# Semaphore ordering of the Vector engine's edge-weight split at the start of the attention scores block

A Trainium2 kernel in raw Bass, reviewed for correctness before it was run.

## The reference

~~~python
import numpy as np
import jax
import jax.numpy as jnp
def _softmax(x, axis=-1):
    return jax.nn.softmax(x, axis=axis)
def _gelu(x):
    return jax.nn.gelu(x, approximate=True)
def _silu(x):
    return jax.nn.silu(x)
def _sigmoid(x):
    return jax.nn.sigmoid(x)
def _layernorm(x, axis=-1, eps=1e-05):
    m = jnp.mean(x, axis=axis, keepdims=True)
    v = jnp.var(x, axis=axis, keepdims=True)
    return (x - m) / jnp.sqrt(v + eps)
def _scatter_add(tgt, idx, src, axis=0):
    return tgt.at[idx].add(src)
def _segment_sum(src, seg, n):
    return jax.ops.segment_sum(src, seg, n)
kernel_name = 'mk_gnn_resnorm_d2_gnn_r64_321876'
def setup_inputs(seed: int=0):
    np.random.seed(seed)
    _w = jnp.asarray
    def _rec_inputs():
        import jax
        import jax.numpy as jnp
        _gk = jax.random.key(seed)
        x = -0.000202 + 1 * jax.random.normal(jax.random.fold_in(_gk, 1), (50000, 128), jnp.float32)
        src = jax.random.randint(jax.random.fold_in(_gk, 2), (25000,), 0, 50000, jnp.int32)
        dst = jnp.minimum((50000 * jax.random.uniform(jax.random.fold_in(_gk, 3), (25000,)) ** 2.0).astype(jnp.int32), 49999)
        _o = jnp.argsort(dst, stable=True)
        src = src[_o]
        dst = dst[_o]
        edge_attr_32 = 0.000196303 + 1.00016 * jax.random.normal(jax.random.fold_in(_gk, 11), (25000, 32), jnp.float32)
        return (x, src, dst, edge_attr_32)
    x, src, dst, edge_attr_32 = _rec_inputs()
    def _L0_gnn_setup():
        import jax, jax.numpy as jnp
        import numpy as np
        N_NODES = 50000
        N_EDGES = 12500
        NINP = 128
        D2 = 2 * NINP
        EPS = 1e-12
        def _l2norm(x):
            n = jnp.sqrt(jnp.sum(x * x, axis=-1, keepdims=True))
            return x / jnp.maximum(n, EPS)
        def _gcn_conv(x, W, b, src, dst, dinv):
            h = x @ W
            norm = dinv[src] * dinv[dst]
            agg = jax.ops.segment_sum(h[src] * norm[:, None], dst, num_segments=x.shape[0])
            agg = agg + (dinv * dinv)[:, None] * h
            return agg + b
        key = jax.random.key(seed)
        ks = jax.random.split(key, 11)
        s1 = 1.0 / np.sqrt(NINP)
        s2 = 1.0 / np.sqrt(D2)
        return {'node_embedding': jax.random.normal(ks[0], (N_NODES, NINP), jnp.float32), 'edge_index': jax.random.randint(ks[1], (2, N_EDGES), 0, N_NODES, dtype=jnp.int64), 'W1': jax.random.normal(ks[2], (NINP, D2), jnp.float32) * s1, 'b1': jnp.zeros((D2,), jnp.float32), 'Wf1': jax.random.normal(ks[3], (D2, D2), jnp.float32) * s2, 'bf1': jnp.zeros((D2,), jnp.float32), 'Wf2': jax.random.normal(ks[4], (D2, D2), jnp.float32) * s2, 'bf2': jnp.zeros((D2,), jnp.float32), 'W2': jax.random.normal(ks[5], (D2, NINP), jnp.float32) * s2, 'b2': jnp.zeros((NINP,), jnp.float32)}
    _L0_gnn_all = _L0_gnn_setup()
    _L0_gnn_in = {k: v for k, v in _L0_gnn_all.items() if k in ('W1', 'b1', 'Wf1', 'bf1', 'Wf2', 'bf2', 'W2', 'b2')}
    del _L0_gnn_all
    def _L1_gnn_setup():
        import jax, jax.numpy as jnp
        import numpy as np
        N, E = (50000, 12500)
        D_IN, HID, H, C, E_DIM = (128, 128, 4, 32, 32)
        key = jax.random.key(seed)
        ks = jax.random.split(key, 16)
        def lin(k, fan_in, fan_out):
            return jax.random.normal(k, (fan_in, fan_out), jnp.float32) / np.sqrt(fan_in)
        return {'x': jax.random.normal(ks[0], (N, D_IN), jnp.float32), 'edge_index': jax.random.randint(ks[1], (2, E), 0, N, jnp.int32), 'edge_attr': jax.random.normal(ks[2], (E, E_DIM), jnp.float32), 'Wq': lin(ks[3], D_IN, HID), 'bq': jnp.zeros((HID,), jnp.float32), 'Wk': lin(ks[4], D_IN, HID), 'bk': jnp.zeros((HID,), jnp.float32), 'Wv': lin(ks[5], D_IN, HID), 'bv': jnp.zeros((HID,), jnp.float32), 'We': lin(ks[6], E_DIM, HID), 'Wskip': lin(ks[7], D_IN, HID), 'bskip': jnp.zeros((HID,), jnp.float32), 'W1': lin(ks[8], HID, HID), 'b1': jnp.zeros((HID,), jnp.float32), 'W2': lin(ks[9], HID, HID), 'b2': jnp.zeros((HID,), jnp.float32)}
    _L1_gnn_all = _L1_gnn_setup()
    _L1_gnn_in = {k: v for k, v in _L1_gnn_all.items() if k in ('Wq', 'bq', 'Wk', 'bk', 'Wv', 'bv', 'We', 'Wskip', 'bskip', 'W1', 'b1', 'W2', 'b2')}
    del _L1_gnn_all
    return {'x': x, 'src': src, 'dst': dst, 'edge_attr_32': edge_attr_32, 'L0_gnn_W1': _L0_gnn_in['W1'], 'L0_gnn_b1': _L0_gnn_in['b1'], 'L0_gnn_Wf1': _L0_gnn_in['Wf1'], 'L0_gnn_bf1': _L0_gnn_in['bf1'], 'L0_gnn_Wf2': _L0_gnn_in['Wf2'], 'L0_gnn_bf2': _L0_gnn_in['bf2'], 'L0_gnn_W2': _L0_gnn_in['W2'], 'L0_gnn_b2': _L0_gnn_in['b2'], 'L1_gnn_Wq': _L1_gnn_in['Wq'], 'L1_gnn_bq': _L1_gnn_in['bq'], 'L1_gnn_Wk': _L1_gnn_in['Wk'], 'L1_gnn_bk': _L1_gnn_in['bk'], 'L1_gnn_Wv': _L1_gnn_in['Wv'], 'L1_gnn_bv': _L1_gnn_in['bv'], 'L1_gnn_We': _L1_gnn_in['We'], 'L1_gnn_Wskip': _L1_gnn_in['Wskip'], 'L1_gnn_bskip': _L1_gnn_in['bskip'], 'L1_gnn_W1': _L1_gnn_in['W1'], 'L1_gnn_b1': _L1_gnn_in['b1'], 'L1_gnn_W2': _L1_gnn_in['W2'], 'L1_gnn_b2': _L1_gnn_in['b2']}
def reference(x, src, dst, edge_attr_32, L0_gnn_W1, L0_gnn_b1, L0_gnn_Wf1, L0_gnn_bf1, L0_gnn_Wf2, L0_gnn_bf2, L0_gnn_W2, L0_gnn_b2, L1_gnn_Wq, L1_gnn_bq, L1_gnn_Wk, L1_gnn_bk, L1_gnn_Wv, L1_gnn_bv, L1_gnn_We, L1_gnn_Wskip, L1_gnn_bskip, L1_gnn_W1, L1_gnn_b1, L1_gnn_W2, L1_gnn_b2):
    import jax
    import jax.numpy as jnp
    def _L0_gnn_ref(node_embedding, edge_index, W1, b1, Wf1, bf1, Wf2, bf2, W2, b2):
        import jax, jax.numpy as jnp
        import numpy as np
        N_NODES = 50000
        N_EDGES = 12500
        NINP = 128
        D2 = 2 * NINP
        EPS = 1e-12
        def _l2norm(x):
            n = jnp.sqrt(jnp.sum(x * x, axis=-1, keepdims=True))
            return x / jnp.maximum(n, EPS)
        def _gcn_conv(x, W, b, src, dst, dinv):
            h = x @ W
            norm = dinv[src] * dinv[dst]
            agg = jax.ops.segment_sum(h[src] * norm[:, None], dst, num_segments=x.shape[0])
            agg = agg + (dinv * dinv)[:, None] * h
            return agg + b
        src, dst = (edge_index[0], edge_index[1])
        n = node_embedding.shape[0]
        deg = jax.ops.segment_sum(jnp.ones(src.shape[0], node_embedding.dtype), dst, num_segments=n) + 1.0
        dinv = jax.lax.rsqrt(deg)
        x = _gcn_conv(node_embedding, W1, b1, src, dst, dinv)
        x = _l2norm(x)
        def f(z):
            z1 = _gcn_conv(z, Wf1, bf1, src, dst, dinv)
            z1 = _l2norm(z1)
            return _gcn_conv(z1, Wf2, bf2, src, dst, dinv) + z
        k1 = f(x)
        k2 = f(x + 0.5 * k1)
        k3 = f(x + 0.5 * k2)
        k4 = f(x + k3)
        x = x + (k1 + 2.0 * k2 + 2.0 * k3 + k4) / 6.0
        return _gcn_conv(x, W2, b2, src, dst, dinv)
    def _L1_gnn_ref(x, edge_index, edge_attr, Wq, bq, Wk, bk, Wv, bv, We, Wskip, bskip, W1, b1, W2, b2):
        import jax, jax.numpy as jnp
        import numpy as np
        N, E = (50000, 12500)
        D_IN, HID, H, C, E_DIM = (128, 128, 4, 32, 32)
        src, dst = (edge_index[0], edge_index[1])
        n = x.shape[0]
        q = (x @ Wq + bq).reshape(n, H, C)
        k = (x @ Wk + bk).reshape(n, H, C)
        v = (x @ Wv + bv).reshape(n, H, C)
        e = (edge_attr @ We).reshape(-1, H, C)
        kj = k[src] + e
        vj = v[src] + e
        alpha = jnp.einsum('ehc,ehc->eh', q[dst], kj) / np.sqrt(C)
        amax = jax.ops.segment_max(alpha, dst, num_segments=n)
        amax = jnp.where(jnp.isfinite(amax), amax, 0.0)
        ex = jnp.exp(alpha - amax[dst])
        denom = jax.ops.segment_sum(ex, dst, num_segments=n)
        alpha = ex / (denom[dst] + 1e-16)
        agg = jax.ops.segment_sum(vj * alpha[:, :, None], dst, num_segments=n)
        out = agg.reshape(n, HID) + (x @ Wskip + bskip)
        h = jax.nn.gelu(out @ W1 + b1, approximate=True)
        h = jax.nn.gelu(h @ W2 + b2, approximate=True)
        return out + h
    edge_index = jnp.stack([src, dst])
    x = _layernorm(x + _L0_gnn_ref(x, edge_index, L0_gnn_W1, L0_gnn_b1, L0_gnn_Wf1, L0_gnn_bf1, L0_gnn_Wf2, L0_gnn_bf2, L0_gnn_W2, L0_gnn_b2), axis=-1)
    x = _layernorm(x + _L1_gnn_ref(x, edge_index, edge_attr_32, L1_gnn_Wq, L1_gnn_bq, L1_gnn_Wk, L1_gnn_bk, L1_gnn_Wv, L1_gnn_bv, L1_gnn_We, L1_gnn_Wskip, L1_gnn_bskip, L1_gnn_W1, L1_gnn_b1, L1_gnn_W2, L1_gnn_b2), axis=-1)
    return x
_drawn_inputs = setup_inputs
def setup_inputs(seed=0):
    import zlib
    import numpy as np
    out = dict(_drawn_inputs(seed))
    spreads = {'L0_gnn_b1': (0.0, 0.364),
     'L0_gnn_bf1': (0.0, 0.1),
     'L0_gnn_bf2': (0.0, 0.1),
     'L0_gnn_b2': (0.0, 0.1),
     'L1_gnn_bq': (0.0, 0.731),
     'L1_gnn_bk': (0.0, 0.8),
     'L1_gnn_bv': (0.0, 0.1),
     'L1_gnn_bskip': (0.0, 0.1),
     'L1_gnn_b1': (0.0, 0.308),
     'L1_gnn_b2': (0.0, 0.1)}
    factors = {}
    for name, (base, spread) in spreads.items():
        noise = np.random.default_rng([zlib.crc32(name.encode()), seed]).standard_normal(out[name].shape)
        drawn = base * np.exp(spread * noise) if base else spread * noise
        out[name] = jnp.asarray(drawn.astype(out[name].dtype))
    for name, factor in factors.items():
        out[name] = (out[name] * factor).astype(out[name].dtype)
    return out
~~~

## The kernel before

This version failed with a data race:

~~~text
RaceCondition: Single-core race (core 0)
READ(a_not_rest) without proper synchronization with prior op WRITE(a_not_rest) which is DVE instruction #14103, but this READ is only synchronized with DVE instructions through #14102.
Prior Instruction I-41880 : DVE TensorScalarPtr wait:S[a_split]>=2 out=[dt.float32@a_not_rest_set:[[1, 128], [1, 1]]] in=[dt.float32@a_is_rest_set:[[1, 128], [1, 1]], -1, 1] op0=AluOpType.mult reverse0=False op1=AluOpType.add reverse1=False apply_transpose=False is_tensor_scalar_addr=False is_scalar_tensor_tensor=False is_tensor_tensor_scan=False negate_second_output=False 
Current Instruction I-41889 : DVE TensorScalarPtr out=[dt.float32@a_w_edge_set:[[384, 98], [1, 384]]] in=[dt.float32@a_w_edge_hi_set:[[384, 98], [1, 384]], dt.float32@a_not_rest_set:[[1, 98], [1, 1]]] op0=AluOpType.mult reverse0=False op1=AluOpType.bypass reverse1=False apply_transpose=False is_tensor_scalar_addr=False is_scalar_tensor_tensor=False is_tensor_tensor_scan=False negate_second_output=False  update:S[a_split]++1
~~~

Parts that the change does not touch are left out, as marked.

~~~python
import concourse.bass as bass
from concourse import mybir
F32 = mybir.dt.float32
F32R = mybir.dt.float32r
BF16 = mybir.dt.bfloat16
I32 = mybir.dt.int32
ALU = mybir.AluOpType
ACT = mybir.ActivationFunctionType
AX = mybir.AxisListType
P = 128
NODES, EDGES = 50000, 25000
D, H2 = 128, 256
HEADS, HC, ED = 4, 32, 32
TE = -(-EDGES // P)
TL = -(-(-(-NODES // P) - TE) // 8) * 8
TN = TE + TL
SLOTS, NPAD = TE * P, TN * P
FILL = NPAD
XW = D + 2
NONE = 1 << 28
L2_EPS, LN_EPS, DEN_EPS = 1e-12, 1e-5, 1e-16
NEG = -3.0e38
RK = (0.5, 0.5, 1.0)
# ... lines 24 to 132 left out
def gnn_kernel(nc, a, out):
    tensors = {}
    def sb(name, shape, dt=F32):
        return nc.alloc_sbuf_tensor(name, list(shape), dt)
    def dram(name, shape, dt=F32):
        return nc.dram_tensor(name, list(shape), dt, kind="Internal").ap()
    class Sems(dict):
        def __missing__(self, name):
            self[name] = nc.alloc_semaphore(name)
            return self[name]
    S = Sems()
# ... lines 144 to 180 left out
    psum = [nc.alloc_psum_tensor(f"bank{i}", [P, 512], F32) for i in range(8)]
# ... lines 182 to 191 left out
def prepare(nc, a, S, counts, m):
# ... lines 193 to 195 left out
    def sb(name, shape, dt=F32):
        return ctx.enter_context(nc.sbuf_tensor(name, list(shape), dt))
    with ctx:
# ... lines 199 to 237 left out
        NV = [0]
# ... lines 239 to 496 left out
def split_weights(nc, a, S, m):
    parts = [("w1", 1, H2, "L0_gnn_W1"), ("wf1", 2, H2, "L0_gnn_Wf1"), ("wf2", 2, H2, "L0_gnn_Wf2"),
             ("w2", 2, D, "L0_gnn_W2")]
    with nc.sbuf_tensor("b_rest", [P, H2], F32) as b_rest:
# ... lines 501 to 551 left out
def local_pass(nc, a, S, counts, m):
    from contextlib import ExitStack
    ctx = ExitStack()
    def sb(name, shape, dt=F32):
        return ctx.enter_context(nc.sbuf_tensor(name, list(shape), dt))
    G, C = 4, 10
    R = 2 * G
    Q = G * C
# ... lines 560 to 874 left out
def coupled_stages(nc, a, S, counts, m):
    from contextlib import ExitStack
    ctx = ExitStack()
    def sb(name, shape, dt=F32):
        t = ctx.enter_context(nc.sbuf_tensor(name, list(shape), dt))
# ... lines 880 to 1084 left out
                dve.wait_ge(S[f"own_in{s}"], ph.ring_at("own_in", j, s))
                if past(j, 2):
                    dve.wait_ge(S["turned"], ph.at("turned", j - 2))
                if first:
                    v.tensor_copy(dinv[:, bass.ds(j * 2, 2)], own[:, s, :, D + 1])
                    v.tensor_copy(m["node_of"][:, bass.ds(j * 2, 2)], own[:, s, :, D])
                    root_deg, least = (m[n][:, bass.ds(j * 2, 2)] for n in ("c_root_deg", "c_least"))
                    v.reciprocal(root_deg, own[:, s, :, D + 1]).then_inc(S["rows_known"], 1)
                    dve.wait_ge(S["rows_known"], ph.at("rows_known", j, 1))
                    v.scalar_tensor_tensor(least, root_deg, L2_EPS ** 2, root_deg, ALU.mult, ALU.mult
                                           ).then_inc(S["rows_known"], 1)
                    for i in range(2):
                        last = v.tensor_scalar(u[:, s % 2, i, 0:D], own[:, s, i, 0:D], own[:, s, i, D + 1:D + 2],
                                               None, ALU.mult)
                    last.then_inc(S["own_scaled"], 1)
                    dve.wait_ge(S["own_scaled"], ph.at("own_scaled", j))
                for i in range(2):
                    last = v.scalar_tensor_tensor(
                        u[:, s % 2, i, 0:win], psum[s % 2][:, i * win:(i + 1) * win],
                        m["lead"][:, bass.ds(j * 2 + i, 1)],
                        u[:, s % 2, i, 0:win] if first else own[:, s, i, :], ALU.mult, ALU.add)
                last.then_inc(S["u_set"], 1)
            def add_rest(j, s):
                dve.wait_ge(S[f"others_in{s}"], ph.ring_at("others_in", j, s))
                count = [0]
                def rest_step(ins):
                    count[0] += 1
                    ins.then_inc(S["rest_set"], 1)
                pr = rest[:, s % 2, :, :]
                if final:
                    rest_step(v.tensor_tensor(pr[:, :, 0:D], zs[0][:, s, :, 0:D],
                                              m["b2"][:].unsqueeze(1).to_broadcast([P, 2, D]), ALU.add))
                elif r == 0:
                    rest_step(v.tensor_scalar(pr, zs[0][:, s, :, :], 1.5, None, ALU.mult))
                elif r < 3:
                    rest_step(v.scalar_tensor_tensor(pr, zs[0][:, s, :, :], RK[r], zs[1][:, s, :, :], ALU.mult, ALU.add))
                else:
                    rest_step(v.tensor_scalar(pr, zs[3][:, s, :, :], -1 / 3, None, ALU.mult))
                    for n, c in enumerate((1 / 3, 2 / 3, 0.5)):
                        dve.wait_ge(S["rest_set"], ph.at("rest_set", j, count[0]))
                        rest_step(v.scalar_tensor_tensor(pr, zs[n][:, s, :, :], c, pr, ALU.mult, ALU.add))
                if end:
                    dve.wait_ge(S["rest_set"], ph.at("rest_set", j, count[0]))
                    for i in range(2):
                        last = v.scalar_tensor_tensor(pr[:, i, :], m[f"bf2_{r}"][:], dinv[:, bass.ds(j * 2 + i, 1)],
                                                      pr[:, i, :], ALU.mult, ALU.add)
                    last.then_inc(S["rest_set"], 1)
            def take(j, s):
                bank, pr = psum[4 + s % 2], rest[:, s % 2, :, :]
                if past(j, 4):
                    dve.wait_ge(S[f"stored{s}"], ph.ring_at("stored", j, s, back=1))
                if normed:
                    dve.wait_ge(S["product"], ph.at("product", j))
                    for i in range(2):
                        last = v.scalar_tensor_tensor(y[:, s, i, :], bank[:, i * H2:(i + 1) * H2],
                                                      dinv[:, bass.ds(j * 2 + i, 1)], m[{"first": "b1", "mid": "bf1"}[kind]][:],
                                                      ALU.mult, ALU.add)
                    last.then_inc(S["taken"], 1)
                    return
                dve.wait_ge(S["rest_set"], ph.at("rest_set", j))
                dve.wait_ge(S["product"], ph.at("product", j))
                by = scale_ if end else dinv
                for i in range(2):
                    last = v.scalar_tensor_tensor(y[:, s, i, 0:wout], bank[:, i * wout:(i + 1) * wout],
                                                  by[:, bass.ds(j * 2 + i, 1)], pr[:, i, 0:wout], ALU.mult, ALU.add)
                last.then_inc(S["taken"], 1)
                if final:
                    dve.wait_ge(S["taken"], ph.at("taken", j))
                    for i in range(2):
                        last = v.bn_stats(m["stats"][:, s, i, :], y[:, s, i, 0:D])
                    last.then_inc(S["chain"], 1)
                    pool_wait(dve, S["chain"], ph.at("chain", j, 1), S["apart"])
                    for i in range(2):
                        last = v.bn_aggr(m["c_mv"][:, s, i, :], m["stats"][:, s, i, :])
                    last.then_inc(S["chain"], 1)
            def clamp(j, s):
                if final:
                    dve.wait_ge(S["chain"], ph.at("chain", j))
                    v.tensor_scalar(ss[:, s, :], m["c_mv"][:, s, :, 1], LN_EPS, None, ALU.add
                                    ).then_inc(S["clamped"], 1)
                else:
                    dve.wait_ge(S["squared"], ph.at("squared", j))
                    if first:
                        dve.wait_ge(S["rows_known"], ph.at("rows_known", j))
                    v.tensor_tensor(ss[:, s, :], ss[:, s, :], m["c_least"][:, bass.ds(j * 2, 2)], ALU.max
                                    ).then_inc(S["clamped"], 1)
            def normalise(j, s):
                dve.wait_ge(S["inverted"], ph.at("inverted", j))
                for i in range(2):
                    last = v.tensor_scalar(y[:, s, i, 0:D], y[:, s, i, 0:D], m["c_mv"][:, s, i, 0:1],
                                           inv[:, s, i:i + 1], ALU.subtract, ALU.mult)
                last.then_inc(S["done"], 1)
            steps = [(0, carry_on(0)), (1, add_own), (0, carry_on(1)), (4, take)]
            if not normed:
                steps.insert(1, (4, add_rest))
            if rooted:
                steps.insert(len(steps) - 1, (5, clamp))
            if final:
                steps.append((ready, normalise))
            skewed(dve, pairs, steps)
def attention(nc, a, S, counts, m):
    from contextlib import ExitStack
    ctx = ExitStack()
    def sb(name, shape, dt=F32):
        t = ctx.enter_context(nc.sbuf_tensor(name, list(shape), dt))
        m[name] = t
        return t
    with ctx:
        sb("alpha", [P, TE, HEADS])
        sb("w_kvq", [P, 3 * D])
        sb("w_skip", [P, D])
        sb("w_up", [P, D])
        sb("w_down", [P, D])
        sb("b_skip", [P, 1])
        sb("b_up", [P, 1])
        sb("b_down", [P, 1])
        sb("neg_half", [P, 2])
        scores(nc, a, S, counts, m)
        shares_beside_far(nc, a, S, counts, m)
        finish_coupled(nc, S, counts, m)
def scores(nc, a, S, counts, m):
    from contextlib import ExitStack
    ctx = ExitStack()
    def sb(name, shape, dt=F32):
        return ctx.enter_context(nc.sbuf_tensor(name, list(shape), dt))
    pairs = TE // 2
    v, psum, ident = nc.vector, m["psum"], m["ident"]
    ph = counts.phase(pairs, {"gathered*": 64, "own_in*": 48, "turned": 1, "copied": 1,
                              "product": 1, "query": 1, "values": 1, "weighed": 1, "alpha": 1, "stored*": 16,
                              "low": 1, "edge_high": 1, "edge_low": 1})
    def past(j, n):
        return not isinstance(j, int) or j >= n
    with ctx:
        rows = sb("a_rows", [P, 4, 4, D])
        K = 3 * ED + 2
        edge = sb("a_edge", [3 * ED, 4, 2 * P])
        edge_parts = sb("a_edge_parts", [K, 4, 2 * P], F32R)
        w_edge = sb("a_w_edge", [K, 3 * D])
        w_edge_hi = sb("a_w_edge_hi", [K, 3 * D], F32R)
        w_edge_lo = sb("a_w_edge_lo", [K, 3 * D])
        w_edge_parts = sb("a_w_edge_parts", [K, 3 * D], F32R)
        w_hi = sb("a_w_hi", [P, 3 * D], F32R)
        w_lo = sb("a_w_lo", [P, 3 * D], F32R)
        is_rest = sb("a_is_rest", [P, 1])
        not_rest = sb("a_not_rest", [P, 1])
        x_hi = sb("a_x_hi", [P, 2, 4 * P], F32R)
        x_lo = sb("a_x_lo", [P, 2, 4 * P], F32R)
        query = sb("a_q", [P, 2, 2, D])
        values = sb("a_v", [P, 4, 2, D])
        weighed = sb("a_w", [P, 2, 2, D])
        al = sb("a_al", [P, 4, 2, HEADS])
        with nc.Block() as block:
            @block.sync
            def _(sp):
                for n, key in enumerate(("Wk", "Wv", "Wq")):
                    sp.dma_start(m["w_kvq"][:, n * D:(n + 1) * D], a["L1_gnn_" + key]).then_inc(S["a_weights"], 16)
                sp.wait_ge(S["a_zeros"], 1)
                for n in range(2):
                    for part in range(3):
                        sp.dma_start(w_edge[part * ED:(part + 1) * ED, n * D:(n + 1) * D], a["L1_gnn_We"]
                                     ).then_inc(S["a_weights"], 16)
                for n, key in enumerate(("bk", "bv", "bq")):
                    sp.dma_start(w_edge[3 * ED:K, n * D:(n + 1) * D], a["L1_gnn_" + key].partition_broadcast(2)
                                 ).then_inc(S["a_weights"], 16)
                for name, key in (("w_skip", "Wskip"), ("w_up", "W1"), ("w_down", "W2")):
                    sp.dma_start(m[name][:], a["L1_gnn_" + key]).then_inc(S["a_weights"], 16)
                for name, key in (("b_skip", "bskip"), ("b_up", "b1"), ("b_down", "b2")):
                    sp.dma_start(m[name][:], a["L1_gnn_" + key].unsqueeze(1)).then_inc(S["a_weights"], 16)
                def load(j, s):
                    if past(j, 4):
                        sp.wait_ge(S["edge_low"], ph.at("edge_low", j - 4))
                    for part in range(3):
                        sp.dma_start(edge[part * ED:(part + 1) * ED, s, :],
                                     a["edge_attr"][0:ED, bass.ds(j * (2 * P), 2 * P)]).then_inc(S[f"own_in{s}"], 16)
                def store(j, s):
                    sp.wait_ge(S["values"], ph.at("values", j))
                    sp.dma_start(m["v_tab"].rearrange("(t p) c -> p t c", p=P)[:, bass.ds(j * 2, 2), :],
                                 values[:, s, :, :]).then_inc(S[f"stored{s}"], 16)
                skewed(sp, pairs, [(0, load), (5, store)])
                for s in range(4):
                    sp.wait_ge(S[f"stored{s}"], ph.ring_end("stored", s))
                sp.wait_ge(S["a_weights"], 288)
            @block.gpsimd
            def _(pool):
                nc.gpsimd.memset(m["neg_half"][:], -0.5).then_inc(S["a_constants"], 1)
                def gather(j, s):
                    if past(j, 4):
                        pool_wait(pool, S["turned"], ph.at("turned", j - 4), S["apart"])
                        pool_wait(pool, S[f"gathered{s}"], ph.ring_at("gathered", j, s, back=1), S["apart"])
                    for n, which in enumerate((m["src_row"], m["dst_row"])):
                        for i in range(2):
                            t = j * 2 + i
                            pool.indirect_dma_start(
                                out=rows[:, s, n * 2 + i, :], out_offset=None, in_=m["x1_tab"],
                                in_offset=bass.IndirectOffsetOnAxis(ap=which[:, t:t + 1], axis=0)
                            ).then_inc(S[f"gathered{s}"], 16)
                for j in range(pairs):
                    gather(j, j % 4)
            @block.tensor
            def _(pe):
                pe.wait_ge(S["a_split"], 4)
                def turn(j, s):
                    pe.wait_ge(S[f"gathered{s}"], ph.ring_at("gathered", j, s))
                    if past(j, 2):
                        pe.wait_ge(S["low"], ph.at("low", j - 2))
                    for i in range(4):
                        last = nc.tensor.transpose(psum[s % 2][:, i * P:(i + 1) * P], rows[:, s, i, :], ident[:])
                    last.then_inc(S["turned"], 1)
                def multiply(j, s):
                    pe.wait_ge(S["low"], ph.at("low", j))
                    pe.wait_ge(S["edge_low"], ph.at("edge_low", j))
                    if past(j, 2):
                        pe.wait_ge(S["values"], ph.at("values", j - 2))
                        pe.wait_ge(S["weighed"], ph.at("weighed", j - 2))
                    for i in range(2):
                        bank = psum[2 + 2 * (s % 2) + i]
                        nc.tensor.matmul(bank[:, 0:3 * D], edge_parts[:, s, i * P:(i + 1) * P], w_edge_parts[:],
                                         start=True, stop=False)
                        for x, w in ((x_hi, w_hi), (x_hi, w_lo), (x_lo, w_hi)):
                            nc.tensor.matmul(bank[:, 0:2 * D], x[:, s % 2, i * P:(i + 1) * P], w[:, 0:2 * D],
                                             start=False, stop=False)
                        for n, (x, w) in enumerate(((x_hi, w_hi), (x_hi, w_lo), (x_lo, w_hi))):
                            last = nc.tensor.matmul(bank[:, 2 * D:3 * D], x[:, s % 2, (2 + i) * P:(3 + i) * P],
                                                    w[:, 2 * D:3 * D], start=False, stop=(n == 2))
                    last.then_inc(S["product"], 1)
                skewed(pe, pairs, [(0, turn), (1, multiply)])
            @block.scalar
            def _(act):
                def copy(j, s):
                    act.wait_ge(S["turned"], ph.at("turned", j))
                    if past(j, 2):
                        act.wait_ge(S["product"], ph.at("product", j - 2))
                    nc.scalar.activation(x_hi[:, s % 2, :], psum[s % 2][:], ACT.Copy).then_inc(S["copied"], 1)
                def edge_high(j, s):
                    act.wait_ge(S[f"own_in{s}"], ph.ring_at("own_in", j, s))
                    if past(j, 4):
                        act.wait_ge(S["product"], ph.at("product", j - 4))
                    nc.scalar.activation(edge_parts[0:3 * ED, s, :], edge[:, s, :], ACT.Copy).then_inc(S["edge_high"], 1)
                def take(j, s):
                    act.wait_ge(S["product"], ph.at("product", j))
                    if past(j, 4):
                        act.wait_ge(S[f"stored{s}"], ph.ring_at("stored", j, s, back=1))
                    for i in range(2):
                        last = nc.scalar.activation(values[:, s, i, :], psum[2 + 2 * (s % 2) + i][:, D:2 * D], ACT.Copy)
                    last.then_inc(S["values"], 1)
                    if past(j, 2):
                        act.wait_ge(S["weighed"], ph.at("weighed", j - 2))
                    for i in range(2):
                        last = nc.scalar.activation(query[:, s % 2, i, :], psum[2 + 2 * (s % 2) + i][:, 2 * D:3 * D],
                                                    ACT.Copy, scale=HC ** -0.5)
                    last.then_inc(S["query"], 1)
                act.wait_ge(S["a_weights"], 288)
                nc.scalar.activation(w_hi[:], m["w_kvq"][:], ACT.Copy).then_inc(S["a_high"], 1)
                nc.scalar.activation(w_edge_hi[:], w_edge[:], ACT.Copy).then_inc(S["a_high"], 1)
                skewed(act, pairs, [(0, edge_high), (0, copy), (1, take)])
            @block.vector
            def _(dve):
                v.memset(w_edge[0:3 * ED, 2 * D:3 * D], 0.0).then_inc(S["a_zeros"], 1)
                v.tensor_reduce(is_rest[:], ident[:, 2 * ED:3 * ED], AX.X, ALU.add).then_inc(S["a_split"], 1)
                dve.wait_ge(S["a_split"], 1)
                v.tensor_tensor(is_rest[:], is_rest[:], ident[:, K - 1:K], ALU.add).then_inc(S["a_split"], 1)
                dve.wait_ge(S["a_split"], 2)
                v.tensor_scalar(not_rest[:], is_rest[:], -1.0, 1.0, ALU.mult, ALU.add)
                for s in range(4):
                    v.tensor_scalar(edge_parts[3 * ED:K, s, :].rearrange("p (i c) -> p i c", c=P),
                                    ident[3 * ED:K, :].unsqueeze(1).to_broadcast([2, 2, P]), 0.0, 1.0,
                                    ALU.mult, ALU.add)
                dve.wait_ge(S["a_weights"], 288)
                dve.wait_ge(S["a_high"], 2)
                v.tensor_tensor(w_lo[:], m["w_kvq"][:], w_hi[:].bitcast(F32), ALU.subtract)
                v.tensor_tensor(w_edge_lo[:], w_edge[:], w_edge_hi[:].bitcast(F32), ALU.subtract)
                v.tensor_scalar(w_edge[:], w_edge_hi[:].bitcast(F32), not_rest[0:K, :], None, ALU.mult
                                ).then_inc(S["a_split"], 1)
                dve.wait_ge(S["a_split"], 3)
                v.scalar_tensor_tensor(w_edge_parts[:], w_edge_lo[:], is_rest[0:K, :], w_edge[:], ALU.mult, ALU.add
                                       ).then_inc(S["a_split"], 1)
                def low(j, s):
                    dve.wait_ge(S["copied"], ph.at("copied", j))
                    v.tensor_tensor(x_lo[:, s % 2, :], psum[s % 2][:], x_hi[:, s % 2, :].bitcast(F32), ALU.subtract
                                    ).then_inc(S["low"], 1)
                def edge_low(j, s):
                    dve.wait_ge(S["edge_high"], ph.at("edge_high", j))
                    mid = edge_parts[ED:2 * ED, s, :]
                    v.tensor_tensor(mid, edge[ED:2 * ED, s, :], mid.bitcast(F32), ALU.subtract
                                    ).then_inc(S["edge_low"], 1)
                def weigh(j, s):
                    dve.wait_ge(S["query"], ph.at("query", j))
                    for i in range(2):
                        last = v.tensor_tensor(weighed[:, s % 2, i, :], psum[2 + 2 * (s % 2) + i][:, 0:D],
                                               query[:, s % 2, i, :], ALU.mult)
                    last.then_inc(S["weighed"], 1)
                    dve.wait_ge(S["weighed"], ph.at("weighed", j))
                    v.tensor_reduce(al[:, s, :, :].rearrange("p i h -> p (i h)"),
                                    weighed[:, s % 2, :, :].rearrange("p i (h c) -> p (i h) c", c=HC),
                                    AX.X, ALU.add).then_inc(S["alpha"], 1)
                def keep(j, s):
                    dve.wait_ge(S["alpha"], ph.at("alpha", j))
                    v.tensor_copy(m["alpha"][:, bass.ds(j * 2, 2), :], al[:, s, :, :])
                skewed(dve, pairs, [(0, edge_low), (0, low), (1, weigh), (3, keep)])
def in_turns(total, steps):
    for t in range(total):
        for start, count, body in steps:
            if 0 <= t - start < count:
                body(t - start)
def shares_beside_far(nc, a, S, counts, m):
    from contextlib import ExitStack
    ctx = ExitStack()
    def sb(name, shape, dt=F32):
        return ctx.enter_context(nc.sbuf_tensor(name, list(shape), dt))
    far, pairs, half = TL // 2, TE // 2, TE // 2
    BEGIN = 18
    total = max(far + 8, BEGIN + pairs + 8)
    wide = D + HEADS
    w = SLOTS // 32
    v, psum, ident = nc.vector, m["psum"], m["ident"]
    fp = counts.phase(far, {"far_in*": 16, "others_in*": 16, "turned": 1,
                            "copied": 1, "skip": 1, "skip_set": 1, "up": 1, "up_set": 1, "down": 1,
                            "down_set": 1, "sum": 1, "back": 1, "y": 1, "stats": 2, "var": 1,
                            "inverse": 1, "done": 1, "scattered*": 32})
    ph = counts.phase(pairs, {"own_in*": 16, "sums_in*": 16, "weighed": 1, "carried": 2, "summed": 2,
                              "den": 3, "shared": 1, "stored*": 16})
    x1 = m["x1_tab"].rearrange("(t p) c -> p t c", p=P)
    def by_tile(line, odd):
        return line.rearrange("h (j o p) -> j o h p", o=2, p=P)[:, odd, :, :]
    with ctx:
        ids_i = sb("r_ids_i", [P, 3, w], I32)
        ids = sb("r_ids", [P, 3, w])
        starts = sb("r_starts", [P, w])
        ends = sb("r_ends", [P, w])
        al = sb("r_al", [P, w])
        up_to = sb("r_up_to", [P, w])
        run_max = sb("run_max", [P, w])
        pair = sb("r_pair", [P, 2])
        row = sb("r_row", [2, P])
        row0 = sb("r_row0", [1, 3, P + 1])
        side = sb("r_side", [P, 2])
        lines = sb("r_lines", [half, 2, HEADS, P])
        max_in = sb("r_max_in", [half, 2, HEADS, P])
        max_odd = sb("r_max_odd", [half, HEADS, P])
        v_in = sb("w_v", [P, 4, 2, D])
        sums = sb("w_sums", [P, 4, 2, P])
        rows = sb("w_rows", [P, 4, 2, wide])
        den = sb("w_dn", [P, 4, 2, HEADS])
        agg = sb("w_agg", [P, 4, 2, D])
        x_in = sb("fl_x", [P, 4, 2, D])
        x_again = sb("fl_x2", [P, 4, 2, D])
        xt = sb("fl_xt", [P, 2, 2 * P])
        skip = sb("fl_skip", [P, 4, 2 * P])
        up = sb("fl_up", [P, 2, 2 * P])
        down = sb("fl_down", [P, 2, 2 * P])
        both = sb("fl_sum", [P, 2, 2 * P])
        y = sb("fl_y", [P, 4, 2, D])
        stats = sb("fl_stats", [P, 4, 2, 6])
        mv = sb("fl_mv", [P, 4, 2, 2])
        var = sb("fl_var", [P, 4, 2])
        inverse = sb("fl_inv", [P, 4, 2])
        with nc.Block() as block:
            @block.sync
            def _(sp):
                def ids_load(_):
                    for h in range(HEADS):
                        for n in range(3):
                            sp.dma_start(ids_i[32 * h:32 * h + 32, n, :],
                                         a["dst_line"][n:n + SLOTS].rearrange("(b w) -> b w", w=w)
                                         ).then_inc(S["r_ids"], 16)
                def line_store(_):
                    sp.wait_ge(S["r_lined"], 2)
                    for odd in range(2):
                        sp.dma_start(by_tile(m["alpha_line"], odd), lines[:, odd, :, :]).then_inc(S["r_line_out"], 16)
                def line_load(_):
                    sp.wait_ge(S["r_line_out"], 32)
                    sp.dma_start(al[:], m["alpha_line"].rearrange("h (b w) -> (h b) w", w=w)).then_inc(S["r_in"], 16)
                def row_move(d):
                    def step(_):
                        sp.wait_ge(S["r_row"], d + 1)
                        for n in range(2):
                            sp.dma_start(row0[0:1, n, 0:P], row[n:n + 1, :]).then_inc(S["r_row_in"], 16)
                    return step
                def max_store(_):
                    sp.wait_ge(S["r_done"], 1)
                    sp.dma_start(m["max_line"].rearrange("h (b w) -> (h b) w", w=w), run_max[:]).then_inc(S["r_out"], 16)
                def max_load(_):
                    sp.wait_ge(S["r_out"], 16)
                    for odd in range(2):
                        sp.dma_start(max_in[:, odd, :, :], by_tile(m["max_line"], odd)).then_inc(S["r_max_in"], 16)
                def load(j):
                    s = j % 4
                    if j >= 4:
                        sp.wait_ge(S["summed"], ph.at("summed", j - 4))
                    sp.dma_start(v_in[:, s, :, :], m["v_tab"].rearrange("(t p) c -> p t c", p=P)[:, j * 2:j * 2 + 2, :]
                                 ).then_inc(S[f"own_in{s}"], 16)
                    sp.dma_start(sums[:, s, :, :], m["sum_tab"][j * 2:j * 2 + 2, :, :].rearrange("t p f -> p t f")
                                 ).then_inc(S[f"sums_in{s}"], 16)
                def store(j):
                    sp.wait_ge(S["shared"], ph.at("shared", j))
                    sp.dma_start(m["agg_tab"].rearrange("(t p) c -> p t c", p=P)[:, j * 2:j * 2 + 2, :],
                                 agg[:, j % 4, :, :]).then_inc(S[f"stored{j % 4}"], 16)
                def far_load(j):
                    s = j % 4
                    if j >= 4:
                        sp.wait_ge(S["turned"], fp.at("turned", j - 4))
                    sp.dma_start(x_in[:, s, :, :], x1[:, TE + j * 2:TE + j * 2 + 2, :]).then_inc(S[f"far_in{s}"], 16)
                def far_again(j):
                    s = j % 4
                    if j >= 4:
                        sp.wait_ge(S["y"], fp.at("y", j - 4))
                    sp.dma_start(x_again[:, s, :, :], x1[:, TE + j * 2:TE + j * 2 + 2, :]
                                 ).then_inc(S[f"others_in{s}"], 16)
                in_turns(total, [(0, far, far_load), (0, 1, ids_load), (2, 1, line_store), (3, 1, line_load),
                                 (7, 1, row_move(0)), (11, 1, row_move(1)), (14, 1, max_store), (15, 1, max_load),
                                 (BEGIN - 2, pairs, load), (BEGIN + 4, pairs, store), (5, far, far_again)])
                for s in range(4):
                    sp.wait_ge(S[f"stored{s}"], ph.ring_end("stored", s))
            @block.gpsimd
            def _(pool):
                def invert(j):
                    pool.wait_ge(S["var"], fp.at("var", j))
                    nc.gpsimd.tensor_tensor(inverse[:, j % 4, :], var[:, j % 4, :], m["neg_half"][:], ALU.pow
                                            ).then_inc(S["inverse"], 1)
                def scatter(j):
                    pool.wait_ge(S["done"], fp.at("done", j))
                    for i in range(2):
                        t = TE + j * 2 + i
                        pool.indirect_dma_start(
                            out=m["out"], in_=y[:, j % 4, i, :], in_offset=None,
                            out_offset=bass.IndirectOffsetOnAxis(ap=m["node_of"][:, t:t + 1], axis=0),
                            bounds_check=NODES - 1, oob_is_err=False).then_inc(S[f"scattered{j % 4}"], 16)
                in_turns(total, [(7, far, scatter), (6, far, invert)])
                for s in range(4):
                    pool.wait_ge(S[f"scattered{s}"], fp.ring_end("scattered", s))
            @block.tensor
            def _(pe):
                def alpha_turn(_):
                    for odd in range(2):
                        for h in range(HEADS):
                            last = nc.tensor.transpose(psum[odd][0:half, h * P:(h + 1) * P], m["alpha"][:, odd::2, h],
                                                       ident[:])
                    last.then_inc(S["r_alpha"], 1)
                def pair_turn(d):
                    def step(_):
                        pe.wait_ge(S["r_pair"], d + 1)
                        nc.tensor.transpose(psum[0][0:2, 0:P], pair[:], ident[:]).then_inc(S["r_turned"], 1)
                    return step
                def side_turn(d):
                    def step(_):
                        pe.wait_ge(S["r_side"], d + 1)
                        nc.tensor.transpose(psum[1][:, 0:1], row0[0:1, 2, 0:P], ident[0:1, 0:1]).then_inc(S["r_back"], 1)
                    return step
                def max_turn(_):
                    pe.wait_ge(S["r_max_in"], 32)
                    pe.wait_ge(S["r_max_odd"], 1)
                    for odd in range(2):
                        for h in range(HEADS):
                            last = nc.tensor.transpose(psum[odd][:, h * half:(h + 1) * half],
                                                       max_odd[:, h, :] if odd else max_in[:, 0, h, :],
                                                       ident[0:half, 0:half])
                    last.then_inc(S["r_max_turned"], 1)
                def add_up(i):
                    def step(j):
                        s = j % 4
                        pe.wait_ge(S["carried"], ph.at("carried", j, i + 1))
                        if i == 0:
                            pe.wait_ge(S[f"sums_in{s}"], ph.ring_at("sums_in", j, s))
                            if j >= 2:
                                pe.wait_ge(S["shared"], ph.at("shared", j - 2))
                        nc.tensor.matmul(psum[s % 2][:, i * wide:(i + 1) * wide], sums[:, s, i, :], rows[:, s, i, :],
                                         start=True, stop=True).then_inc(S["summed"], 1)
                    return step
                def turn(j):
                    s = j % 4
                    pe.wait_ge(S[f"far_in{s}"], fp.ring_at("far_in", j, s))
                    if j >= 1:
                        pe.wait_ge(S["copied"], fp.at("copied", j - 1))
                    for i in range(2):
# ... lines 1559 to 1787 left out
def finish_coupled(nc, S, counts, m):
    from contextlib import ExitStack
    ctx = ExitStack()
    def sb(name, shape, dt=F32):
        return ctx.enter_context(nc.sbuf_tensor(name, list(shape), dt))
# ... lines 1793 to 1946 left out
def kernel(**inputs):
# ... lines 1948 to 1971 left out
    a = {n[3:]: nc.dram_tensor(n, v.shape, mybir.dt.from_np(v.dtype), kind="ExternalInput").ap()
         for n, v in arrays.items()}
    out = nc.dram_tensor("out_dram", [NODES, D], F32, kind="ExternalOutput").ap()
# ... lines 1975 to 1978 left out
~~~

## The change

The scores block builds a float32r hi/lo stack of the edge weights and biases, choosing rows with the masks `is_rest` and `not_rest`. The earlier version read `not_rest` with no semaphore after its write on the same engine. This version gives that write an increment of `a_split` and makes the Vector engine wait for 3 before the masks are used. The two later thresholds move up by one, to 4 on the Vector engine and 5 on the Tensor engine.

~~~diff
--- before.py
+++ after.py
@@ -1281,9 +1281,9 @@
                 for j in range(pairs):
                     gather(j, j % 4)
             @block.tensor
             def _(pe):
-                pe.wait_ge(S["a_split"], 4)
+                pe.wait_ge(S["a_split"], 5)
                 def turn(j, s):
                     pe.wait_ge(S[f"gathered{s}"], ph.ring_at("gathered", j, s))
                     if past(j, 2):
                         pe.wait_ge(S["low"], ph.at("low", j - 2))
@@ -1343,20 +1343,21 @@
                 v.tensor_reduce(is_rest[:], ident[:, 2 * ED:3 * ED], AX.X, ALU.add).then_inc(S["a_split"], 1)
                 dve.wait_ge(S["a_split"], 1)
                 v.tensor_tensor(is_rest[:], is_rest[:], ident[:, K - 1:K], ALU.add).then_inc(S["a_split"], 1)
                 dve.wait_ge(S["a_split"], 2)
-                v.tensor_scalar(not_rest[:], is_rest[:], -1.0, 1.0, ALU.mult, ALU.add)
+                v.tensor_scalar(not_rest[:], is_rest[:], -1.0, 1.0, ALU.mult, ALU.add).then_inc(S["a_split"], 1)
                 for s in range(4):
                     v.tensor_scalar(edge_parts[3 * ED:K, s, :].rearrange("p (i c) -> p i c", c=P),
                                     ident[3 * ED:K, :].unsqueeze(1).to_broadcast([2, 2, P]), 0.0, 1.0,
                                     ALU.mult, ALU.add)
                 dve.wait_ge(S["a_weights"], 288)
                 dve.wait_ge(S["a_high"], 2)
+                dve.wait_ge(S["a_split"], 3)
                 v.tensor_tensor(w_lo[:], m["w_kvq"][:], w_hi[:].bitcast(F32), ALU.subtract)
                 v.tensor_tensor(w_edge_lo[:], w_edge[:], w_edge_hi[:].bitcast(F32), ALU.subtract)
                 v.tensor_scalar(w_edge[:], w_edge_hi[:].bitcast(F32), not_rest[0:K, :], None, ALU.mult
                                 ).then_inc(S["a_split"], 1)
-                dve.wait_ge(S["a_split"], 3)
+                dve.wait_ge(S["a_split"], 4)
                 v.scalar_tensor_tensor(w_edge_parts[:], w_edge_lo[:], is_rest[0:K, :], w_edge[:], ALU.mult, ALU.add
                                        ).then_inc(S["a_split"], 1)
                 def low(j, s):
                     dve.wait_ge(S["copied"], ph.at("copied", j))
~~~

## The check

The check is the build for the chip, then a run in the instruction-level simulator with its race detector on. The run must end, and the outputs must be finite and agree with the reference within bounds. The ways it can end:

A. it passes
B. a data race: two accesses to the same memory (SBUF, PSUM or DRAM) that nothing orders, a PSUM bank conflict among them
C. a semaphore race: a wait that different increments can meet, or an increment or clear that is not ordered with a wait and can change what the wait sees
D. deadlock or hang: instructions wait on each other for ever, whether the build finds the cycle, the simulator stops, or the run times out
E. NaN or inf turns up in an output or on the way
F. wrong values: finite, but they differ from the reference by more than the check allows
G. a read of memory that was never written or still holds another tile's data, or an access out of bounds
H. the build refuses the kernel: no space, an operand or instruction that the hardware rules do not allow, or a check of the builder such as low-precision accumulation
I. the chip stops the program with an error

## The review, before the run

**The `a_split` counts.** Every visible increment is on the Vector engine, in program order:
- 1: the reduce into `is_rest`
- 2: the add into `is_rest`
- 3: `not_rest`
- 4: the masked `w_edge`
- 5: `w_edge_parts`

The Vector waits are 1, 2, 3 and 4, each placed after its producer and before its reader. `pe.wait_ge(S["a_split"], 5)` needs the last one. No threshold is left stale, none exceeds the total of 5, and a single engine increments, so no wait can be met by the wrong increment.

**Remaining same-engine reads after writes.** The old report counts Vector instructions, so a wait on a later one covers every earlier one. `w_edge_lo` has no increment, but it precedes the masked `w_edge`, whose increment gives 4. `scalar_tensor_tensor(w_edge_parts...)` waits for 4, which covers `w_edge_lo`, `w_edge` and `is_rest`. `w_lo` and the ones rows of `edge_parts` also precede increment 5, so the Tensor engine's reads are covered.

**Reuse of `w_edge`.** `w_edge_lo` reads `w_edge`, and the next Vector instruction overwrites it with no wait between them. This is a write after a read on one in-order engine, not the read-after-write hazard that the Trainium skill's VectorE page describes. The old report named only the read of `not_rest`, so it does not settle this. This is the place that deserves the least trust. ScalarE's read of `w_edge` is closed by `dve.wait_ge(S["a_high"], 2)`.

**Weights.** The DMAs number 3+6+3+3+3 = 18, and 18·16 = 288, which matches all three waits. `w_edge` is fully written: the memset covers rows 0–95 of columns 256–383, `We` covers rows 0–95 of columns 0–255, and the biases cover rows 96–97. No unwritten bytes are read.

**Mask values.** K = 98. `ident[:, 64:96]` summed gives ones on partitions 64–95, and `ident[:, 97:98]` adds partition 97. The rows become hi, hi, lo, bias hi, bias lo. They meet edge hi, edge lo, edge hi, one, one, which is the usual three-term split.

**Loop rings.**
- `own_in*` is 48 per trip, from three DMAs.
- `gathered*` is 64, from four gathers.
- `edge[s]` is reloaded only after `edge_low(j-4)`, which follows `edge_high(j-4)`.
- `edge_parts[s]` is rewritten after `product(j-4)`.
- `x_hi` waits for `product(j-2)`. `x_lo` follows that through `copied`.
- `values` waits for its store. `query` waits for `weighed(j-2)`.
- `al` and `weighed` are reused only after a later Vector self-wait.

**PSUM.** Banks 0 and 1 alternate for transposes, and `turn(j)` waits for `low(j-2)`, which itself follows `copied`. Banks 2/3 and 4/5 alternate for products, guarded by `values(j-2)` and `weighed(j-2)`. `weigh` starts after `query`, so ScalarE and VectorE do not read one bank together. The first matmul has `start=True` over 384 columns, and the later ones accumulate on subsets of them.

**Deadlock.** The startup chain runs from the memset to `a_zeros`, the DMAs, `a_weights`, `a_high`, the Vector split and finally the Tensor engine. Nothing in it waits backwards. At turn t, each cross-engine wait in the loop names work of the same or an earlier turn that sits earlier in the dependency chain. `take(j)` needs `store(j-4)`, which sits behind `load(j+1)`. That load needs only `edge_low(j-3)`.

**Operand rules.** Partition starts are 0, 32 and 96. The two inputs of `edge_low` share a quadrant. The change adds no operand and no buffer, and the earlier version already built.

**Residual risk.** The previous run stopped at this setup, so that run says nothing about the score loop or the stages after it. Part of those stages is not shown.

A 0.79, B 0.09, C 0.02, D 0.02, E 0.01, F 0.04, G 0.02, H 0.01, I 0.00

Forecast: A

## The result

The version failed with a data race.

~~~text
RaceCondition: Single-core race (core 0)
WRITE(a_w_edge) without proper synchronization with prior op READ(a_w_edge) which is DVE instruction #14109, but this WRITE is only synchronized with DVE instructions through #14103.
Prior Instruction I-41889 : DVE TensorTensor out=[dt.float32@a_w_edge_lo_set:[[384, 98], [1, 384]]] in=[dt.float32@a_w_edge_set:[[384, 98], [1, 384]], dt.float32@a_w_edge_hi_set:[[384, 98], [1, 384]]] op=AluOpType.subtract 
Current Instruction I-41890 : DVE TensorScalarPtr out=[dt.float32@a_w_edge_set:[[384, 98], [1, 384]]] in=[dt.float32@a_w_edge_hi_set:[[384, 98], [1, 384]], dt.float32@a_not_rest_set:[[1, 98], [1, 1]]] op0=AluOpType.mult reverse0=False op1=AluOpType.bypass reverse1=False apply_transpose=False is_tensor_scalar_addr=False is_scalar_tensor_tensor=False is_tensor_tensor_scan=False negate_second_output=False  update:S[a_split]++1
~~~

## The repair

A later version passed the same check. Against the failing version:

~~~diff
--- before.py
+++ after.py
@@ -1214,18 +1214,19 @@
                               "low": 1, "edge_high": 1, "edge_low": 1})
     def past(j, n):
         return not isinstance(j, int) or j >= n
     with ctx:
         rows = sb("a_rows", [P, 4, 4, D])
         K = 3 * ED + 2
         edge = sb("a_edge", [3 * ED, 4, 2 * P])
         edge_parts = sb("a_edge_parts", [K, 4, 2 * P], F32R)
         w_edge = sb("a_w_edge", [K, 3 * D])
+        w_edge_most = sb("a_w_edge_most", [K, 3 * D])
         w_edge_hi = sb("a_w_edge_hi", [K, 3 * D], F32R)
         w_edge_lo = sb("a_w_edge_lo", [K, 3 * D])
         w_edge_parts = sb("a_w_edge_parts", [K, 3 * D], F32R)
         w_hi = sb("a_w_hi", [P, 3 * D], F32R)
         w_lo = sb("a_w_lo", [P, 3 * D], F32R)
         is_rest = sb("a_is_rest", [P, 1])
         not_rest = sb("a_not_rest", [P, 1])
         x_hi = sb("a_x_hi", [P, 2, 4 * P], F32R)
         x_lo = sb("a_x_lo", [P, 2, 4 * P], F32R)
@@ -1348,22 +1349,22 @@
                 for s in range(4):
                     v.tensor_scalar(edge_parts[3 * ED:K, s, :].rearrange("p (i c) -> p i c", c=P),
                                     ident[3 * ED:K, :].unsqueeze(1).to_broadcast([2, 2, P]), 0.0, 1.0,
                                     ALU.mult, ALU.add)
                 dve.wait_ge(S["a_weights"], 288)
                 dve.wait_ge(S["a_high"], 2)
                 dve.wait_ge(S["a_split"], 3)
                 v.tensor_tensor(w_lo[:], m["w_kvq"][:], w_hi[:].bitcast(F32), ALU.subtract)
                 v.tensor_tensor(w_edge_lo[:], w_edge[:], w_edge_hi[:].bitcast(F32), ALU.subtract)
-                v.tensor_scalar(w_edge[:], w_edge_hi[:].bitcast(F32), not_rest[0:K, :], None, ALU.mult
+                v.tensor_scalar(w_edge_most[:], w_edge_hi[:].bitcast(F32), not_rest[0:K, :], None, ALU.mult
                                 ).then_inc(S["a_split"], 1)
                 dve.wait_ge(S["a_split"], 4)
-                v.scalar_tensor_tensor(w_edge_parts[:], w_edge_lo[:], is_rest[0:K, :], w_edge[:], ALU.mult, ALU.add
+                v.scalar_tensor_tensor(w_edge_parts[:], w_edge_lo[:], is_rest[0:K, :], w_edge_most[:], ALU.mult, ALU.add
                                        ).then_inc(S["a_split"], 1)
                 def low(j, s):
                     dve.wait_ge(S["copied"], ph.at("copied", j))
                     v.tensor_tensor(x_lo[:, s % 2, :], psum[s % 2][:], x_hi[:, s % 2, :].bitcast(F32), ALU.subtract
                                     ).then_inc(S["low"], 1)
                 def edge_low(j, s):
                     dve.wait_ge(S["edge_high"], ph.at("edge_high", j))
                     mid = edge_parts[ED:2 * ED, s, :]
                     v.tensor_tensor(mid, edge[ED:2 * ED, s, :], mid.bitcast(F32), ALU.subtract
~~~

## Which parts matter

Each of these was run through the same check:

- only the part of the repair at lines 1223 to 1223 (from `w_edge_hi = sb("a_w_edge_hi", [K, 3 * D], F32R)`) of the failing version: failed with a data race, as before

## Why

**The fault.** Two neighbouring Vector instructions use `w_edge` with nothing between them:

- `v.tensor_tensor(w_edge_lo[:], w_edge[:], w_edge_hi[:].bitcast(F32), ALU.subtract)` reads it.
- `v.tensor_scalar(w_edge[:], w_edge_hi[:].bitcast(F32), not_rest[0:K, :], None, ALU.mult` overwrites it.

The read carries no increment, and no wait stands between it and the write. This is a write after a read on one engine. The detector does not accept program order as ordering there.

**The numbers.** The earlier report gives the write of `not_rest` as DVE instruction #14103. In code order the four `edge_parts` instructions of the `for s in range(4)` loop follow as #14104 to #14107. Then `w_lo` is #14108 and `w_edge_lo` is #14109, which is the number the new message gives to the prior read.

The last wait before the overwrite that says anything new about the Vector engine is `dve.wait_ge(S["a_split"], 3)`. It is met by the increment on `not_rest`, so it covers the engine through #14103, as the message says. The waits on `a_weights` and `a_high` do not help. Behind them lies only the earlier memset that raises `a_zeros`, then the DMAs and the ScalarE copies. So #14109 is not covered when the write comes.

**What the change did.** It cured the reported read of `not_rest`: coverage moved from #14102 to #14103. The read and overwrite of `w_edge` stood in the version before as well. There the run stopped on the same overwriting instruction, at its `not_rest` input. The change did not create the second race; it let the run get as far as reporting it.

**The repair.** The masked hi part now goes to a new tensor, `w_edge_most`, and the final `scalar_tensor_tensor` reads that tensor. After `w_edge_lo` nothing in this setup writes `w_edge`, so the pair no longer conflicts. The write to `w_edge_most` is ordered before its reader by the increment already there and `dve.wait_ge(S["a_split"], 4)`. This removes the conflict itself; it does not merely silence the check.

The part run shows which line is not enough by itself. The declaration alone, `w_edge_most = sb("a_w_edge_most", [K, 3 * D])`, failed with a data race as before, so the extra space or shifted addresses cure nothing. By the code, the redirected output is the line that removes the race. The changed input of the last instruction keeps the result right, since otherwise it would add the unmasked `w_edge`. The declaration is needed only so that these two lines have a tensor to name. The two use lines were not run apart from each other.

**Another cure, not run.** An increment on `w_edge_lo` and a wait for it before the overwrite, with the later thresholds raised by one (Vector 5, Tensor 6), should also order the pair without a new buffer.

**Not settled.** The part run's message text is not printed. No run shows whether the simulator's values would have been right without the detector.

## On a chip

Nothing shown settles it: the Trainium skill's VectorE page measures stale reads after a write on the same engine, but reports no case of an overwrite passing an earlier instruction's reads. By the code, if the overwrite did get ahead, `w_edge_lo` would become 0 minus hi on the rows where `is_rest` is 1, and `w_edge_parts` would silently carry that in place of the low part.

## The review in hindsight

The review went to the right place, called it the one "that deserves the least trust", and yet leaned towards a pass on this sentence: "This is a write after a read on one in-order engine, not the read-after-write hazard that the Trainium skill's VectorE page describes." Leaning on it assumed that the race detector orders a same-engine write after a read by program order. No line or message supported this, and B was left at 0.09.

The review did say that the old report "does not settle this". That was true, but the report's form pointed the other way. It measures order by how far the engine is "synchronized with DVE instructions", on the engine's own instructions. Applied to this pair, `a_split` 3 reaches only `not_rest`, six instructions before the `w_edge_lo` read.

The review used that very counting rule for the reads of `w_edge_lo` and `w_edge`. The same count for the overwrite would have found it uncovered. The old report also named this overwriting instruction, with `a_w_edge_set` as its output, so its other operands were the first to check.

The counts of `a_split`, the 288, and the coverage of the reads were right.

## What to carry to other kernels

When a race report is repaired by a new increment and wait, check every other operand of the reported instruction, its output included, because the run may have stopped at the first of several races. Within a Block, for each compute write on an engine, find the last compute instruction of that same engine that its waits or an explicit drain cover, and require every earlier compute reader of those bytes on that engine to lie within it; compute readers on other engines need the same check against the waits on those engines. Here the detector did not take program order on the Vector engine as enough for a write after a read. Writing the intermediate to its own buffer removed this pair, while merely allocating the buffer did not cure the failure; a buffer that is itself reused needs the same check.
